# A change to a kernel

A Trainium2 kernel in raw Bass. Each change is traced through the code before it is run; then its result is given, and at the end why.

## The inputs

From the reference program:

~~~python
kernel_name = 'mk_adaln_d2_jaxref_r8_5ba522'
~~~

The reference program's inputs, by name, type and shape:

~~~text
L0_attn_x: float32 [2, 1024, 128]
L0_attn_w_qkv: float32 [384, 128]
L0_attn_b_qkv: float32 [384]
L0_attn_w_lepe: float32 [128, 1, 3]
L0_attn_b_lepe: float32 [128]
L0_ffn_wqkv: float32 [2, 128, 1536]
L0_ffn_q_scale: float32 [2, 64]
L0_ffn_k_scale: float32 [2, 64]
L0_ffn_wo: float32 [2, 512, 128]
L0_ffn_ln_g: float32 [2, 128]
L0_ffn_ln_b: float32 [2, 128]
L0_ffn_w1: float32 [2, 128, 682]
L0_ffn_b1: float32 [2, 682]
L0_ffn_w2: float32 [2, 341, 128]
L0_ffn_b2: float32 [2, 128]
L0_c: float32 [2, 128]
L0_wmod: float32 [128, 768]
L1_attn_Wq: float32 [128, 128]
L1_attn_bq: float32 [128]
L1_attn_Wk: float32 [128, 128]
L1_attn_bk: float32 [128]
L1_attn_Wv: float32 [128, 128]
L1_attn_bv: float32 [128]
L1_attn_gamma: float32 [128]
L1_attn_beta: float32 [128]
L1_ffn_Wg: float32 [4, 128, 4]
L1_ffn_bg: float32 [4, 4]
L1_ffn_W1: float32 [4, 128, 512]
L1_ffn_b1: float32 [4, 512]
L1_ffn_W2: float32 [4, 512, 128]
L1_ffn_b2: float32 [4, 128]
L1_c: float32 [2, 128]
L1_wmod: float32 [128, 768]
~~~

## The kernel

This version passes the check below. Parts that the changes do not touch are left out, as marked.

~~~python
from contextlib import ExitStack, contextmanager
import numpy as np
import concourse.bass as bass
import concourse.mybir as mybir
F32 = mybir.dt.float32
BF16 = mybir.dt.bfloat16
F32R = mybir.dt.float32r
ALU = mybir.AluOpType
ACT = mybir.ActivationFunctionType
AX = mybir.AxisListType
P = 128
BATCH, SEQ, DIM = 2, 1024, 128
TOK = BATCH * SEQ
CHUNK = 512
CHUNKS = TOK // CHUNK
TILES = TOK // P
SEQ_TILES = SEQ // P
EPS = 1e-5
HEADS, HEAD_DIM = 16, 8
# ... lines 20 to 22 left out
SPLIT_ROWS = 9 * HEAD_DIM
ROWS = SPLIT_ROWS + 2
RING = 3
DEPTH, W_HEADS, W_DIM, WINDOW, HID = 2, 8, 64, 64, 341
# ... lines 27 to 33 stand in the diff
HID_TILES = (128, 128, 85)
ROUNDS, EXPERTS, FF = 4, 4, 512
FF_TILES = FF // P
def high_part(dve, dst, src):
    return dve.tensor_copy(dst, src)
def low_part(dve, dst, src, high):
    return dve.tensor_tensor(dst, src, high.bitcast(F32), ALU.subtract)
def matmul_split(pe, out, w_high, w_low, x_high, x_low, start=True, stop=True):
    pe.matmul(out, w_high, x_high, start=start, stop=False)
    pe.matmul(out, w_high, x_low, start=False, stop=False)
    return pe.matmul(out, w_low, x_high, start=False, stop=stop)
def shape_constants():
# ... lines 46 to 69 left out
    scale = (base[None, :] ** power[:, None]).astype(f)
# ... lines 71 to 79 left out
    band = np.where((j >= q) & (j <= q + WINDOW), 0.0, MASKED).astype(f)
    first = np.where((np.arange(P)[:, None] < WINDOW) & (j < WINDOW), f(MASKED), band).astype(f)
    c["band"] = np.stack([np.tile(band, (1, 2)), np.tile(first, (1, 2))], 1)
# ... lines 83 to 86 left out
def sems(nc, *names):
    return [nc.alloc_semaphore(n) for n in names]
@contextmanager
def scope(nc):
    before = nc.snapshot_sems()
# ... lines 92 to 98 left out
def prologue(nc, k, A):
    PARTS = 6
    c_in, w_in, ident_in, loaded, silu, mods, exps, chain = sems(
# ... lines 102 to 104 left out
    with ctx:
# ... lines 106 to 110 left out
        block = ctx.enter_context(nc.Block())
        @block.sync
        def _(sp):
            sp.dma_start(k.c[:, :], A["c"]).then_inc(c_in, 16)
            for l in range(2):
                sp.dma_start(w[:, l, :], A[f"wmod{l}"]).then_inc(w_in, 16)
            sp.dma_start(k.ident[:, :], A["identity"]).then_inc(ident_in, 16)
            sp.dma_start(k.ones_mean[:, :], A["ones_mean"]).then_inc(loaded, 16)
            sp.wait_ge(loaded, 32)
        @block.scalar
        def _(act):
            act.dma_start(k.x[:, :], A["x"]).then_inc(loaded, 16)
            act.wait_ge(c_in, 16)
            act.activation(e[:, :], k.c[:, :], ACT.Exp, scale=-1.0).then_inc(exps, 1)
        @block.tensor
        def _(pe):
            pe.wait_ge(w_in, 32)
            pe.wait_ge(silu, 1)
            for l in range(2):
                for m in range(PARTS):
                    last = pe.matmul(ps[:, l, m, :], w[:, l, m * DIM:(m + 1) * DIM],
                                     s[:, l * BATCH:(l + 1) * BATCH], start=True, stop=True)
            last.then_inc(mods, 1)
        @block.vector
        def _(dve):
# ... lines 136 to 144 left out
            dve.tensor_tensor(s[:, :], k.c[:, :], e[:, :], ALU.mult).then_inc(silu, 1)
# ... lines 146 to 149 left out
            link(dve.tensor_scalar(t[:, :, :, :], t[:, :, :, :], -1.0, None, ALU.add))
            link(dve.tensor_tensor(k.mod[:, :, 2::3, :], k.mod[:, :, 2::3, :], t[:, :, :, :], ALU.mult))
            link(dve.tensor_scalar(k.mod[:, :, 2::3, :], k.mod[:, :, 2::3, :], 0.25, None, ALU.max))
            link(dve.tensor_tensor(k.mod[:, :, 2::3, :], k.mod[:, :, 2::3, :], t[:, :, :, :], ALU.mult))
# ... lines 154 to 160 stand in the diff
        d = ctx.enter_context(nc.sbuf_tensor(f"{tag}_centred_x", [P, TOK], F32))
        sq = ctx.enter_context(nc.sbuf_tensor(f"{tag}_square", [P, TOK], F32))
        dev = ctx.enter_context(nc.sbuf_tensor(f"{tag}_deviation", [P, TILES], F32))
        inv = ctx.enter_context(nc.sbuf_tensor(f"{tag}_inverse", [P, TILES], F32))
        at = [slice(c * CHUNK, (c + 1) * CHUNK) for c in range(CHUNKS)]
        tiles = [slice(4 * c, 4 * c + 4) for c in range(CHUNKS)]
# ... lines 167 to 172 stand in the diff
                pe.matmul(k.psum[:, c, :], k.ones_mean[:, :], src[:, at[c]], start=True, stop=True).then_inc(mean, 1)
            def variance(c):
                pe.wait_ge(squared, c + 1)
                if c >= 2:
                    pe.wait_ge(rooted, c - 1)
# ... lines 178 to 241 left out
class OperandRing:
    def __init__(self, nc, k, tag, ctx):
        def tiles(name):
            return [ctx.enter_context(nc.sbuf_tensor(f"{tag}_{name}{r}", [ROWS, GROUP, SEQ], BF16))
                    for r in range(RING)]
        self.parts = k.parts
        self.q, self.k = tiles("q_op"), tiles("k_op")
        self.loaded = sems(nc, *(f"{tag}_operands_loaded{r}" for r in range(RING)))
    def load(self, sp, unit):
# ... lines 251 to 258 left out
def project_heads(nc, k, tag, h, A, rotary, operands):
# ... lines 260 to 266 left out
    with ctx:
        def sb(name, shape, dt=F32):
            return ctx.enter_context(nc.sbuf_tensor(f"{tag}_{name}", shape, dt))
        w = sb("w", [P, 3 * DIM])
        bias = sb("b", [P, 3])
        val = sb("val", [P, NU, CHUNK])
        part = [sb(n, [P, 2, TOK], BF16) for n in ("hi", "mid", "lo")]
# ... lines 274 to 284 left out
        bank = [k.psum[:, i, :] for i in range(8)]
        cols = [slice(c * CHUNK, (c + 1) * CHUNK) for c in range(CHUNKS)]
# ... lines 287 to 290 left out
        block = ctx.enter_context(nc.Block())
# ... lines 292 to 346 left out
        def _(act):
# ... lines 348 to 363 left out
            def v_bias(c):
                act.wait_ge(v_ps, c + 1)
                act.activation((k.v_ch if rotary else vraw)[:, cols[c]], bank[4 + c % 2], ACT.Identity,
                               bias=bias[:, 2:3]).then_inc(v_done, 1)
# ... lines 368 to 441 left out
def attention(nc, k, tag, scale, causal, operands, pool_aside=None):
# ... lines 443 to 455 left out
    PB = 4
    ctx = ExitStack()
    with ctx:
        def sb(name, shape, dt=F32):
            return ctx.enter_context(nc.sbuf_tensor(f"{tag}_{name}", shape, dt))
        q_op, k_op, loaded = operands.q, operands.k, operands.loaded
# ... lines 462 to 507 left out
        block = ctx.enter_context(nc.Block())
# ... lines 509 to 540 left out
        def _(pe):
# ... lines 542 to 563 left out
            def score(it, r, s, j):
# ... lines 565 to 571 left out
            def values(it, r, s):
# ... lines 573 to 580 left out
                for j in range(GROUP):
                    out = out_bank[32 * j:32 * j + 32, :]
                    pr = probs[:, s % PB, j, :]
# ... lines 584 to 700 left out
        def _(pool):
# ... lines 702 to 720 left out
            def stage(it, r):
                src = k.v_tok[:, :, it, :].rearrange("p t (h c) -> p t h c", c=HEAD_DIM)
# ... lines 723 to 746 left out
class Lepe:
    def __init__(self, nc, k, A, ctx):
        self.loaded, self.taps_done = sems(nc, "taps_loaded", "taps_done")
        self.tap = ctx.enter_context(nc.sbuf_tensor("lepe_taps", [P, 4], F32))
        self.acc = ctx.enter_context(nc.sbuf_tensor("lepe", [P, BATCH, SEQ], F32))
        self.term = ctx.enter_context(nc.sbuf_tensor("lepe_term", [P, BATCH, SEQ], F32))
        self.v = k.v_ch[:, :].rearrange("p (b n) -> p b n", b=BATCH)
        self.source = A["lepe"]
# ... lines 755 to 760 left out
        for weight, dst, src in ((0, slice(1, SEQ), slice(0, SEQ - 1)), (2, slice(0, SEQ - 1), slice(1, SEQ))):
# ... lines 762 to 767 left out
def residual_attention(nc, k, tag, lepe):
# ... lines 769 to 771 left out
    with nc.Block() as block:
        @block.tensor
        def _(pe):
            for c in range(CHUNKS):
                b, t0 = c // 2, c % 2 * 4
                for t in range(4):
                    last = pe.transpose(k.psum[:, c, t * P:(t + 1) * P],
                                        k.att[:, t0 + t, b * GROUPS:(b + 1) * GROUPS, :].rearrange("p g c -> p (g c)"),
                                        k.ident[:, :])
                last.then_inc(turned, 1)
        @block.vector
        def _(dve):
# ... lines 784 to 787 left out
            for c in range(CHUNKS):
                b, at = c // 2, slice(c % 2 * CHUNK, (c % 2 + 1) * CHUNK)
                dve.wait_ge(turned, c + 1)
                dve.tensor_tensor(acc[:, b, at], acc[:, b, at], k.psum[:, c, :], ALU.add).then_inc(drained, 1)
# ... lines 792 to 794 left out
def windowed_layers(nc, k, A, part):
    with ExitStack() as ctx:
        def sb(name, shape, dt=F32):
            return ctx.enter_context(nc.sbuf_tensor(f"win_{name}", shape, dt))
# ... lines 799 to 801 left out
        s.w_high, s.w_low = sb("wqkv_high", [P, 3, INNER], F32R), sb("wqkv_low", [P, 3, INNER], F32R)
        s.wo = sb("wo", [P, PAIRS, DIM])
        s.w1 = sb("w1", [P, 2 * HID])
        s.w1_high, s.w1_low = sb("w1_high", [P, 2 * HID], F32R), sb("w1_low", [P, 2 * HID], F32R)
# ... lines 806 to 835 stand in the diff
                for b in range(BATCH):
                    at = slice(b * SEQ, (b + 1) * SEQ)
                    dve.scalar_tensor_tensor(k.x[:, at], s.y[:, at], part(0, 5)(b), k.x[:, at], ALU.mult, ALU.add)
LN_G, LN_B, B2, B1_A, B1_G, COLS = 0, 1, 2, 3, 6, 9
def shift_tokens(dve, s, done=None):
    half = DIM // 2
    y = s.y[:, :].rearrange("p (b n) -> p b n", b=BATCH)
    h = s.h[:, :].rearrange("p (b n) -> p b n", b=BATCH)
    dve.tensor_copy(h[0:half], y[0:half])
    dve.tensor_copy(h[half:P, :, 1:SEQ], y[half:P, :, 0:SEQ - 1])
    last = dve.memset(h[half:P, :, 0:1], 0.0)
# ... lines 847 to 897 stand in the diff
        def tok(i):
            return slice(i * P, (i + 1) * P)
        def heads(ap):
            return ap.rearrange("p (h d) -> p h d", h=W_HEADS)
        def pairs(ap):
            return ap.rearrange("p (j n) -> p j n", j=PAIRS)
        def shifts(i):
# ... lines 905 to 931 stand in the diff
                a = tok(i)
                pe.matmul(bank, s.h_high[:, a], s.w_high[:, which, :], start=True, stop=False)
                pe.matmul(bank, s.h_high[:, a], s.w_low[:, which, :], start=False, stop=False)
                return pe.matmul(bank, s.h_low[:, a], s.w_high[:, which, :], start=False, stop=True)
            def project_q(i):
                pe.wait_ge(h_low_done, 2 * (i // 4 + 1))
                if i:
                    pe.wait_ge(q_rotated, 3 * i)
                project(i, 0, q_bank).then_inc(q_ready, 1)
            def project_k(i):
                if i:
                    pe.wait_ge(k_rotated, 3 * i)
                project(i, 1, k_bank).then_inc(k_ready, 1)
            def project_v(i):
                if i:
                    pe.wait_ge(q_taken, i)
                project(i, 2, qv_bank).then_inc(v_ready, 1)
            def turn_q(i):
                pe.wait_ge(q_scaled, i + 1)
                pe.wait_ge(v_taken, i + 1)
                for j in range(PAIRS):
                    last = pe.transpose(qv_bank[:, j * P:(j + 1) * P], qk[:, i % Q_RING, 0, j * P:(j + 1) * P],
                                        k.ident[:, :])
# ... lines 955 to 962 stand in the diff
                    last = pe.transpose(ko_bank[:, j * P:(j + 1) * P], qk[:, i % Q_RING, 1, j * P:(j + 1) * P],
                                        k.ident[:, :])
                last.then_inc(k_turned, 1)
            def score(u):
                i, g = u // 2, u % 2
                if g == 0:
                    pe.wait_ge(q_taken, i + 1)
                    pe.wait_ge(k_passed, i + 1)
# ... lines 971 to 977 stand in the diff
                for j in range(2):
                    for e, w in ((0, 0), (1, 1), (0, 1), (1, 0)):
                        rows, at = slice(e * W_DIM, (e + 1) * W_DIM), slice(w * WINDOW, (w + 1) * WINDOW)
                        last = pe.matmul(s_banks[at, e, j, :], q_ch[rows, i % 2, 2 * g + j, at],
                                         k_ch[rows, i % K_RING, 2 * g + j, w * WINDOW:w * WINDOW + KEYS],
# ... lines 983 to 1053 stand in the diff
                at = slice(c * CHUNK, (c + 1) * CHUNK)
                act.activation(s.h_high[0:half, at], s.y[0:half, at], ACT.Copy).then_inc(h_high_done, 1)
                b0 = int(c % 2 == 0)
                lo, hi = c * CHUNK + b0, (c + 1) * CHUNK
                act.activation(s.h_high[half:P, lo:hi], s.y[half:P, lo - 1:hi - 1], ACT.Copy)\
                   .then_inc(h_high_done, 1)
            def square(i, which, bank, ready, reduced, done):
# ... lines 1061 to 1063 left out
                act.activation(sq[:, which, :], bank, ACT.Square).then_inc(done, 1)
            def root(c):
                act.wait_ge(q_reduced, 4 * c + 4)
                act.wait_ge(k_reduced, 4 * c + 4)
                at = stat[:, 4 * c:4 * c + 4, :, :]
                act.activation(at, at, ACT.Sqrt).then_inc(rooted, 1)
            def take_q(i):
                act.wait_ge(q_turned, i + 1)
                if i >= 2:
                    act.wait_ge(scored, 2 * (i - 2) + 2)
                act.activation(q_ch[:, i % 2, :, :], pairs(qv_bank), ACT.Copy).then_inc(q_taken, 1)
            def take_k(i):
# ... lines 1076 to 1083 stand in the diff
                act.wait_ge(v_ready, i + 1)
                if i >= V_RING:
# ... lines 1086 to 1132 stand in the diff
        def _(dve):
            def split_h(c):
                at = slice(c * CHUNK, (c + 1) * CHUNK)
                dve.wait_ge(h_high_done, 2 * c + 1)
                low_part(dve, s.h_low[0:half, at], s.y[0:half, at], s.h_high[0:half, at]).then_inc(h_low_done, 1)
                b0 = int(c % 2 == 0)
                lo, hi = c * CHUNK + b0, (c + 1) * CHUNK
                dve.wait_ge(h_high_done, 2 * c + 2)
                low_part(dve, s.h_low[half:P, lo:hi], s.y[half:P, lo - 1:hi - 1], s.h_high[half:P, lo:hi])\
                    .then_inc(h_low_done, 1)
# ... lines 1143 to 1161 stand in the diff
                dve.tensor_reduce(stat[:, i, which, :], heads(sq[:, which, :]), AX.X, ALU.add).then_inc(done, 1)
            def invert(c):
                dve.wait_ge(rooted, c + 1)
                at = stat[:, 4 * c:4 * c + 4, :, :]
# ... lines 1166 to 1192 stand in the diff
            for b in range(BATCH):
# ... lines 1194 to 1233 stand in the diff
                pool.tensor_tensor(at, at, part[:, which, :], ALU.add).then_inc(done, 1)
            def scale(i, which, added, done):
                pool.wait_ge(inverted, i // 4 + 1)
                pool.wait_ge(added, i + 1)
# ... lines 1238 to 1250 stand in the diff
        def _(act):
            act.wait_ge(s.weights_loaded, 16 * LAYER_WEIGHTS * (l + 1))
            act.activation(s.w1_high[:, :], s.w1[:, :], ACT.Copy).then_inc(high, 1)
        @block.vector
        def _(dve):
# ... lines 1256 to 1268 stand in the diff
                w, at = slice(first + i * P, first + i * P + m), slice(c * CHUNK, (c + 1) * CHUNK)
                return matmul_split(pe, k.psum[0:m, i if first == 0 else 3 + i, :], s.w1_high[:, w], s.w1_low[:, w],
                                    s.h_high[:, at], s.h_low[:, at])
            def up(c):
# ... lines 1273 to 1295 left out
        def _(act):
            for c in range(CHUNKS):
                for i, m in enumerate(HID_TILES):
# ... lines 1299 to 1301 left out
                    act.activation(gelu[0:m, c % 2, i, :], k.psum[0:m, 3 + i, :], ACT.Gelu,
                                   bias=s.cols[0:m, B1_G + i:B1_G + i + 1]).then_inc(gelu_done, 1)
        @block.vector
        def _(dve):
            def split_h(c):
                at = slice(c * CHUNK, (c + 1) * CHUNK)
                high_part(dve, s.h_high[:, at], s.h[:, at]).then_inc(high, 1)
                dve.wait_ge(high, c + 1)
                low_part(dve, s.h_low[:, at], s.h[:, at], s.h_high[:, at]).then_inc(split, 1)
# ... lines 1311 to 1329 left out
def add_heads(nc, k, tag, h, once):
    loaded = sems(nc, *(f"{tag}_z_loaded{c}" for c in range(CHUNKS)))
    once_loaded, cleared, same_done, z_done, turned = sems(nc, *(f"{tag}_{n}" for n in (
        "once_loaded", "z_cleared", "z_compared", "z_guarded", "z_turned")))
    with (nc.sbuf_tensor(f"{tag}_z_raw", [P, TILES, DIM], F32) as raw,
          nc.sbuf_tensor(f"{tag}_z_same", [P, TILES, DIM], F32) as same,
          nc.sbuf_tensor(f"{tag}_z_tok", [P, TILES, DIM], F32) as z, nc.Block() as block):
        tiles = [slice(4 * c, 4 * c + 4) for c in range(CHUNKS)]
        @block.sync
        def _(sp):
            rows = k.z.rearrange("b h (n q) d -> (b h n) (q d)", q=DIM // HEAD_DIM)
            rows = rows.rearrange("(t p) c -> p t c", p=P)
            for c in range(CHUNKS):
                sp.dma_start(raw[:, tiles[c], :], rows[:, tiles[c], :]).then_inc(loaded[c], 16)
            sp.dma_start(*once).then_inc(once_loaded, 16)
            sp.wait_ge(once_loaded, 16)
        @block.tensor
        def _(pe):
            for c in range(CHUNKS):
                pe.wait_ge(z_done, c + 1)
                for t in range(4):
                    last = pe.transpose(k.psum[:, c, t * P:(t + 1) * P], z[:, 4 * c + t, :], k.ident[:, :])
                last.then_inc(turned, 1)
# ... lines 1353 to 1368 left out
def causal_block(nc, k, A, part):
    with ExitStack() as a:
        k.v_ch = a.enter_context(nc.sbuf_tensor("v_ch1", [P, TOK], F32))
        k.v_tok = a.enter_context(nc.sbuf_tensor("v_tok1", [P, SEQ_TILES, UNITS, 32], F32))
# ... lines 1373 to 1382 left out
def experts(nc, k, A, part):
    with ExitStack() as ctx:
        def sb(name, shape, dt=F32):
            return ctx.enter_context(nc.sbuf_tensor(f"moe_{name}", shape, dt))
# ... lines 1387 to 1389 left out
        w1 = sb("w1", [P, EXPERTS, FF])
        w2 = sb("w2", [P, EXPERTS, FF_TILES, DIM])
# ... lines 1392 to 1411 left out
        ex = sb("exp", [P, TILES, EXPERTS])
# ... lines 1413 to 1416 left out
        total = sb("total", [P, TILES])
        cols = [slice(c * CHUNK, (c + 1) * CHUNK) for c in range(CHUNKS)]
# ... lines 1419 to 1423 left out
        loaded, first_high, w2_high_done = sems(nc, "moe_loaded", "moe_first_high", "moe_w2_high")
        with nc.Block() as block:
            @block.sync
            def _(sp):
                for dst, src in loads:
                    sp.dma_start(dst, src).then_inc(loaded, 16)
            @block.gpsimd
            def _(pool):
                pool.memset(rows[:, :, :], 0.0)
# ... lines 1433 to 1435 left out
            def _(dve):
                high_part(dve, cur_high[:, :], cur[:, :]).then_inc(first_high, 1)
                dve.wait_ge(loaded, 16 * len(loads))
                high_part(dve, w1_high[:, :, :], w1[:, :, :]).then_inc(first_high, 1)
                dve.wait_ge(first_high, 2)
                low_part(dve, cur_low[:, :], cur[:, :], cur_high[:, :])
                low_part(dve, w1_low[:, :, :], w1[:, :, :], w1_high[:, :, :])
            @block.gpsimd
            def _(pool):
                pool.wait_ge(loaded, 16 * len(loads))
                pool.tensor_copy(select[:, :, :], select32[:, :, :])
                pool.wait_ge(w2_high_done, 1)
                pool.tensor_tensor(w2_low[:, :, :, :], w2[:, :, :, :], w2_high[:, :, :, :].bitcast(F32), ALU.subtract)
            @block.scalar
            def _(act):
                act.wait_ge(loaded, 16 * len(loads))
                act.activation(w2_high[:, :, :, :], w2[:, :, :, :], ACT.Copy).then_inc(w2_high_done, 1)
        NSTEP = CHUNKS * EXPERTS
        BY_DVE = FF_TILES - 1
        with (nc.Fori(0, ROUNDS) as r,
# ... lines 1456 to 1521 left out
            def _(act):
# ... lines 1523 to 1532 left out
                for n in range(NSTEP):
# ... lines 1534 to 1537 left out
                    for f in range(FF_TILES):
                        act.wait_ge(up_done, FF_TILES * n + f + 1)
                        act.activation(hidden[:, n % 2, f, :], k.psum[:, f, :], ACT.Gelu_apprx_tanh,
                                       bias=b1[:, e, f:f + 1]).then_inc(gelu_done, 1)
# ... lines 1542 to 1638 left out
            def _(dve):
                for c in range(CHUNKS):
                    dve.scalar_tensor_tensor(k.x[:, cols[c]], cur[:, cols[c]], part(1, 5)(c * CHUNK // SEQ),
                                             k.x[:, cols[c]], ALU.mult, ALU.add)
def build(nc, A, out, stages="ABCD"):
    k = Core()
    k.A = A
    with ExitStack() as ctx:
        def sb(name, shape, dt=F32):
            return ctx.enter_context(nc.sbuf_tensor(name, shape, dt))
        k.x = sb("x_ch", [P, TOK])
        k.ident = sb("ident", [P, P])
# ... lines 1651 to 1655 left out
        k.psum = ctx.enter_context(nc.psum_tensor("psum", [P, 8, 512], F32))
# ... lines 1657 to 1660 left out
        def part(l, i):
            return lambda b: m[:, l, i, b:b + 1]
        if "A" in stages:
            with scope(nc), ExitStack() as a:
                k.v_ch = a.enter_context(nc.sbuf_tensor("v_ch0", [P, TOK], F32))
                k.v_tok = a.enter_context(nc.sbuf_tensor("v_tok0", [P, SEQ_TILES, UNITS, 32], F32))
# ... lines 1667 to 1687 left out
            def _(sp):
                sp.dma_start(out, k.x[:, :]).then_inc(stored, 16)
                sp.wait_ge(stored, 16)
def lay_out(inputs):
    i = {n: np.asarray(a) for n, a in inputs.items()}
    f = np.ascontiguousarray
    A = dict(shape_constants())
# ... lines 1695 to 1714 left out
    scales = np.stack([i["L0_ffn_q_scale"], i["L0_ffn_q_scale"][:, rot],
# ... lines 1716 to 1719 left out
    w2 = np.pad(i["L0_ffn_w2"], ((0, 0), (0, 3 * P - HID), (0, 0)))
    A["win_w2"] = f(w2.reshape(DEPTH, 3, P, DIM).transpose(0, 2, 1, 3))
    cols = np.zeros((DEPTH, P, COLS), np.float32)
# ... lines 1723 to 1733 left out
    A = {n[3:]: nc.dram_tensor(n, a.shape, mybir.dt.from_np(a.dtype), kind="ExternalInput").ap()
         for n, a in arrays.items()}
# ... lines 1736 to 1739 left out
~~~

## The check

Each version is built for the chip and then run in the instruction-level simulator with its race detector on. The run must end, and the outputs must be finite and agree with the reference within bounds. A version can fail by a data race, a semaphore race, a deadlock, NaN or inf, wrong values, a read of memory that it has not written, or a refusal by the build. The simulator fills memory that was never written with NaN and refuses most reads of bytes that still belong to an earlier tile.

## Change 1, to the kernel above

~~~diff
--- before.py
+++ after.py
@@ -27,7 +27,6 @@
 INNER = W_HEADS * W_DIM
 PAIRS = W_HEADS // 2
 QUAD = W_HEADS // 2
-V_COLS = W_DIM + 1
 QK_SCALE = 8.0
 KEYS = 2 * WINDOW
 MASKED = -1e37
@@ -154,7 +153,7 @@
             dve.wait_ge(ident_in, 16)
             dve.tensor_copy(k.ident_bf[:, :], k.ident[:, :])
 LN_SEMS = ("mean", "centred", "squared", "var", "rooted", "inverse", "spread", "scaled", "shifted")
-def layer_norm(nc, k, tag, src, dst, scale, shift, residual=None, names=sems):
+def layer_norm(nc, k, tag, src, dst, scale, shift, residual=None, names=sems, aside=None):
     mean, centred, squared, var, rooted, inverse, spread, scaled, shifted = names(nc, *(f"{tag}_{n}" for n in LN_SEMS))
     ctx = ExitStack()
     with ctx:
@@ -167,6 +166,8 @@
         var_bank = [k.psum[:, 4 + c % 2, 4 * c:4 * c + 4] for c in range(CHUNKS)]
         spread_bank = [k.psum[:, i, :] for i in (6, 7, 0, 1)]
         block = ctx.enter_context(nc.Block())
+        if aside:
+            block.gpsimd(aside)
         @block.tensor
         def _(pe):
             for c in range(CHUNKS):
@@ -806,30 +807,33 @@
         s.w2 = sb("w2", [P, 3, DIM])
         s.cols = sb("cols", [P, COLS])
         s.scales = sb("scales", [P, 4, W_DIM])
+        s.raw = sb("wqkv", [P, 3, INNER])
+        s.table = sb("table", [P, 4, SEQ_TILES, W_DIM])
         s.xpos = sb("xpos", [P, 4, SEQ_TILES, W_DIM])
         s.band32 = sb("band32", [P, 2, 2 * KEYS])
         s.band = sb("band", [P, 2, 2 * KEYS], BF16)
         once = [(s.band32[:, :, :], A["band"]), (s.xpos[:, :, :, :], A["xpos"])]
         loaded, s.weights_loaded = sems(nc, "win_constants_loaded", "layer_weights_loaded")
+        prologues = [LayerPrologue(nc, s, A, l) for l in range(DEPTH)]
         with nc.Block() as block:
             @block.sync
             def _(sp):
                 for dst, src in once:
                     sp.dma_start(dst, src).then_inc(loaded, 16)
-        layer_norm(nc, k, "ln1", k.x, s.y, part(0, 4), part(0, 3))
-        with nc.Block() as block:
-            @block.vector
-            def _(dve):
-                dve.wait_ge(loaded, 16 * len(once))
-                dve.tensor_copy(s.band[:, :, :], s.band32[:, :, :])
+                prologues[0].load(sp)
+        def constants_and_weights(pool):
+            pool.wait_ge(loaded, 16 * len(once))
+            pool.tensor_copy(s.band[:, :, :], s.band32[:, :, :])
+            prologues[0].prepare(pool)
+        layer_norm(nc, k, "ln1", k.x, s.y, part(0, 4), part(0, 3), aside=constants_and_weights)
         for l in range(DEPTH):
-            window_layer(nc, k, s, A, l)
+            window_layer(nc, k, s, prologues[l], l)
             with nc.sbuf_tensor(f"win_h{l}", [P, TOK], F32) as s.h:
                 ffn_start(nc, s, l)
                 with rearmed(nc, *(f"ln5{l}_{n}" for n in LN_SEMS)) as own:
                     layer_norm(nc, k, f"ln5{l}", s.h, s.h, lambda b: s.cols[:, LN_G:LN_G + 1],
                                lambda b: s.cols[:, LN_B:LN_B + 1], names=lambda nc, *names: own)
-                geglu(nc, k, s, l)
+                geglu(nc, k, s, l, prologues[l + 1] if l + 1 < DEPTH else None)
         with nc.Block() as block:
             @block.vector
             def _(dve):
@@ -847,51 +851,41 @@
     if done is not None:
         last.then_inc(done, 1)
 LAYER_WEIGHTS = 3
-def window_layer(nc, k, s, A, l):
+def window_layer(nc, k, s, prologue, l):
     LAG_V, LAG_T, LAG_S, LAG_O, LAG_Y = 4, 5, 6, 7, 8
     SLOTS = TILES + LAG_Y
     UNITS_W = 2 * TILES
     Q_RING, V_RING, K_RING = 6, 4, 3
     with (rearmed(nc, *(f"{n}_{l}" for n in (
-                  "win_wqkv_loaded", "win_scales_loaded", "win_cols_loaded", "win_w_high", "win_w_low", "win_h_high",
-                  "win_h_low", "win_folded", "win_cleared", "win_q_ready", "win_k_ready", "win_v_ready",
-                  "win_q_squared", "win_k_squared", "win_q_rotated", "win_k_rotated", "win_q_summed", "win_k_summed",
-                  "win_q_reduced", "win_k_reduced", "win_rooted", "win_floored", "win_inverted", "win_q_added",
-                  "win_k_added", "win_q_scaled", "win_k_scaled", "win_q_turned", "win_k_turned", "win_q_taken",
-                  "win_k_taken", "win_k_passed", "win_v_taken", "win_scored", "win_max", "win_less", "win_exp",
-                  "win_p_turned", "win_p_taken", "win_valued", "win_sum_inverse", "win_normed", "win_o_turned",
-                  "win_o_taken", "win_projected", "win_y_added")), *(f"win_v_shifted{r}_{l}" for r in range(V_RING))) as
-          (wqkv_in, scales_in, cols_in, w_high_done, w_low_done,
-           h_high_done, h_low_done, folded, cleared, q_ready, k_ready, v_ready,
-           q_squared, k_squared, q_rotated, k_rotated, q_half, k_half,
-           q_reduced, k_reduced, rooted, floored, inverted, q_added,
-           k_added, q_scaled, k_scaled, q_turned, k_turned, q_taken,
-           k_taken, k_passed, v_taken, scored, max_done,
-           less_done, exp_done, p_turned, p_taken, valued, sum_inverse, normed,
-           o_turned, o_taken, projected, y_added, *v_shifted),
+                  "win_h_high", "win_h_low", "win_cleared", "win_q_ready", "win_k_ready", "win_v_ready", "win_q_squared",
+                  "win_k_squared", "win_q_rotated", "win_k_rotated", "win_q_reduced", "win_k_reduced",
+                  "win_rooted", "win_floored", "win_inverted", "win_q_added", "win_k_added", "win_q_scaled",
+                  "win_k_scaled", "win_q_turned", "win_k_turned", "win_q_taken", "win_k_passed", "win_v_taken",
+                  "win_scored", "win_max", "win_exp", "win_summed", "win_sum_inverse", "win_normed",
+                  "win_p_turned", "win_p_taken", "win_valued", "win_o_taken", "win_projected", "win_y_added")), *(f"win_v_shifted{r}_{l}" for r in range(V_RING))) as
+          (h_high_done, h_low_done, cleared, q_ready, k_ready, v_ready, q_squared, k_squared, q_rotated, k_rotated,
+           q_reduced, k_reduced, rooted, floored, inverted, q_added, k_added, q_scaled, k_scaled, q_turned,
+           k_turned, q_taken, k_passed, v_taken, scored, max_done, exp_done, summed, sum_inverse, normed, p_turned,
+           p_taken, valued, o_taken, projected, y_added, *v_shifted),
           ExitStack() as ctx):
         def sb(name, shape, dt=F32):
             return ctx.enter_context(nc.sbuf_tensor(f"wl{l}_{name}", shape, dt))
-        raw = sb("raw", [P, 3, INNER])
-        table = sb("table", [P, 4, SEQ_TILES, W_DIM])
         qk = sb("qk", [P, Q_RING, 2, INNER])
         part = sb("part", [P, 2, INNER])
         sq = sb("sq", [P, 2, INNER])
         stat = sb("stat", [P, TILES, 2, W_HEADS])
         q_ch = sb("q_ch", [P, 2, PAIRS, P])
         k_ch = sb("k_ch", [P, K_RING, PAIRS, WINDOW + P])
-        v = sb("v", [P, V_RING, W_HEADS, V_COLS])
-        vs = sb("v_shift", [P, V_RING, W_HEADS, V_COLS])
+        v = sb("v", [P, V_RING, INNER])
+        vs = sb("v_shift", [P, V_RING, INNER])
         mx = sb("mx", [P, UNITS_W, QUAD])
-        sm = sb("sm", [P, 2, 2, 2, KEYS])
-        pr = sb("pr", [P, 2, 2, 2, KEYS])
+        pr = sb("pr", [P, 3, 2, 2, KEYS])
         pt = sb("pt", [P, 2, 2, 2, P])
-        ri = sb("ri", [P, UNITS_W, 2, 2])
-        o_tok = sb("o_tok", [P, 2, W_HEADS, W_DIM])
+        total = sb("total", [P, UNITS_W, QUAD])
         o_ch = sb("o_ch", [P, 2, PAIRS, P])
         s_banks = k.psum[:, 0:2, 0:2 * KEYS].rearrange("p e (j n) -> p e j n", j=2)
         p_bank = k.psum[:, 2, :].rearrange("p (j e n) -> p j e n", j=2, e=2)
-        o_bank = k.psum[:, 3, 0:QUAD * V_COLS].rearrange("p (j e n) -> p j e n", j=2, e=2)
+        o_bank = k.psum[:, 3, :].rearrange("p (j n) -> p j n", j=PAIRS)
         q_bank, k_bank, qv_bank, ko_bank = (k.psum[:, i, :] for i in (4, 5, 6, 7))
         half = DIM // 2
         block = ctx.enter_context(nc.Block())
@@ -905,27 +899,20 @@
             return 16 * (2 * (i // V_RING + 1) - int(i % V_RING == 0))
         @block.sync
         def _(sp):
-            sp.dma_start(raw[:, :, :], A["win_wqkv"][l]).then_inc(wqkv_in, 16)
-            sp.dma_start(s.scales[:, :, :], A["win_scales"][l]).then_inc(scales_in, 16)
-            sp.dma_start(s.cols[:, :], A["win_cols"][l]).then_inc(cols_in, 16)
-            for dst, src in ((s.wo[:, :, :], A["win_wo"][l]), (s.w1[:, :], A["win_w1"][l]),
-                             (s.w2[:, :, :], A["win_w2"][l])):
-                sp.dma_start(dst, src).then_inc(s.weights_loaded, 16)
-            sp.wait_ge(cleared, 3)
+            prologue.load_rest(sp)
             for i in range(TILES):
                 sp.wait_ge(v_taken, i + 1)
                 if i >= V_RING:
                     sp.wait_ge(valued, 2 * (i - V_RING) + 2)
-                sp.dma_start(vs[W_DIM:P, i % V_RING, :, :], v[0:W_DIM, i % V_RING, :, :])\
+                sp.dma_start(vs[W_DIM:P, i % V_RING, :], v[0:W_DIM, i % V_RING, :])\
                   .then_inc(v_shifted[i % V_RING], 16)
                 if i + 1 < TILES:
                     if i + 1 >= V_RING:
                         sp.wait_ge(valued, 2 * (i + 1 - V_RING) + 2)
-                    sp.dma_start(vs[0:W_DIM, (i + 1) % V_RING, :, :], v[W_DIM:P, i % V_RING, :, :])\
+                    sp.dma_start(vs[0:W_DIM, (i + 1) % V_RING, :], v[W_DIM:P, i % V_RING, :])\
                       .then_inc(v_shifted[(i + 1) % V_RING], 16)
             for i in range(TILES - V_RING, TILES):
                 sp.wait_ge(v_shifted[i % V_RING], shifts(i))
-            sp.wait_ge(cols_in, 16)
         @block.tensor
         def _(pe):
             def project(i, which, bank):
@@ -955,8 +942,8 @@
                 last.then_inc(q_turned, 1)
             def turn_k(i):
                 pe.wait_ge(k_scaled, i + 1)
-                if i >= 3:
-                    pe.wait_ge(y_added, i - 2)
+                if i >= 4:
+                    pe.wait_ge(y_added, i - 3)
                 elif i:
                     pe.wait_ge(k_passed, i)
                 for j in range(PAIRS):
@@ -971,7 +958,7 @@
                     if i:
                         pe.wait_ge(k_passed, i)
                 if u:
-                    pe.wait_ge(less_done, u)
+                    pe.wait_ge(exp_done, QUAD * u)
                 for e in range(2):
                     pe.matmul(k.psum[:, e, 0:2 * KEYS], k.ident_bf[:, :], s.band[:, int(i % SEQ_TILES == 0), :],
                               start=True, stop=False, skip_group_check=True)
@@ -983,71 +970,61 @@
                                          start=False, stop=True, skip_group_check=True)
                 last.then_inc(scored, 1)
             def turn_p(u):
-                pe.wait_ge(exp_done, u + 1)
+                pe.wait_ge(normed, u + 1)
                 if u:
                     pe.wait_ge(p_taken, u)
                 for j in range(2):
                     for e in range(2):
-                        last = pe.transpose(p_bank[:, j, e, :], pr[:, u % 2, e, j, :], k.ident[:, :])
+                        last = pe.transpose(p_bank[:, j, e, :], pr[:, u % 3, e, j, :], k.ident[:, :])
                 last.then_inc(p_turned, 1)
             def values(u):
                 i, g = u // 2, u % 2
                 pe.wait_ge(p_taken, u + 1)
-                pe.wait_ge(v_shifted[i % V_RING], shifts(i))
-                if u:
-                    pe.wait_ge(normed, u)
+                if g == 0:
+                    pe.wait_ge(v_shifted[i % V_RING], shifts(i))
+                    if i:
+                        pe.wait_ge(o_taken, i)
                 for j in range(2):
-                    for e in range(2):
-                        for w, source in ((0, vs), (1, v)):
-                            at = slice(w * WINDOW, (w + 1) * WINDOW)
-                            last = pe.matmul(o_bank[at, j, e, :], pt[:, u % 2, j, e, at],
-                                             source[:, i % V_RING, 4 * g + 2 * j + e, :], start=True, stop=True,
-                                             skip_group_check=True)
+                    for w, source in ((0, vs), (1, v)):
+                        for e in range(2):
+                            at, d = slice(w * WINDOW, (w + 1) * WINDOW), slice(e * W_DIM, (e + 1) * W_DIM)
+                            h = 4 * g + 2 * j + e
+                            last = pe.matmul(o_bank[d, 2 * g + j, at], source[:, i % V_RING, h * W_DIM:(h + 1) * W_DIM],
+                                             pt[:, u % 2, j, e, at], start=True, stop=True, skip_group_check=True)
                 last.then_inc(valued, 1)
-            def turn_o(i):
-                pe.wait_ge(normed, 2 * i + 2)
-                if i + 2 < TILES:
-                    pe.wait_ge(k_passed, i + 3)
-                elif i:
-                    pe.wait_ge(y_added, i)
-                for j in range(PAIRS):
-                    last = pe.transpose(ko_bank[:, j * P:(j + 1) * P],
-                                        o_tok[:, i % 2, 2 * j:2 * j + 2, :].rearrange("p h d -> p (h d)"),
-                                        k.ident[:, :])
-                last.then_inc(o_turned, 1)
             def project_o(i):
                 pe.wait_ge(o_taken, i + 1)
+                pe.wait_ge(k_passed, min(i + 4, TILES))
                 for j in range(PAIRS):
                     last = pe.matmul(ko_bank[:, 0:P], s.wo[:, j, :], o_ch[:, i % 2, j, :],
                                      start=j == 0, stop=j == PAIRS - 1)
                 last.then_inc(projected, 1)
-            pe.wait_ge(w_low_done, 1)
             pe.wait_ge(s.weights_loaded, 16 * LAYER_WEIGHTS * (l + 1))
+            pe.wait_ge(cleared, 1)
             for n in range(SLOTS):
-                if LAG_Y <= n:
-                    project_o(n - LAG_Y)
                 if LAG_T <= n < TILES + LAG_T:
                     turn_q(n - LAG_T)
                     turn_k(n - LAG_T)
-                if LAG_S <= n < TILES + LAG_S:
-                    score(2 * (n - LAG_S) + 1)
                 if n < TILES:
                     project_q(n)
                 if LAG_S <= n < TILES + LAG_S:
-                    turn_p(2 * (n - LAG_S))
+                    score(2 * (n - LAG_S) + 1)
+                if LAG_O <= n < TILES + LAG_O:
+                    turn_p(2 * (n - LAG_O) + 1)
                 if n < TILES:
                     project_k(n)
+                if LAG_Y <= n:
+                    project_o(n - LAG_Y)
                 if LAG_O <= n < TILES + LAG_O:
-                    values(2 * (n - LAG_O) + 1)
+                    values(2 * (n - LAG_O))
                 if LAG_T <= n < TILES + LAG_T:
                     score(2 * (n - LAG_T))
                 if LAG_V <= n < TILES + LAG_V:
                     project_v(n - LAG_V)
                 if LAG_S <= n < TILES + LAG_S:
-                    turn_p(2 * (n - LAG_S) + 1)
-                    values(2 * (n - LAG_S))
+                    turn_p(2 * (n - LAG_S))
                 if LAG_O <= n < TILES + LAG_O:
-                    turn_o(n - LAG_O)
+                    values(2 * (n - LAG_O) + 1)
         @block.scalar
         def _(act):
             def split_h(c):
@@ -1076,8 +1053,7 @@
                 act.wait_ge(k_turned, i + 1)
                 if i >= 2:
                     act.wait_ge(scored, 2 * (i - 2) + 2)
-                act.activation(k_ch[:, i % K_RING, :, WINDOW:WINDOW + P], pairs(ko_bank), ACT.Copy)\
-                   .then_inc(k_taken, 1)
+                act.activation(k_ch[:, i % K_RING, :, WINDOW:WINDOW + P], pairs(ko_bank), ACT.Copy)
                 act.activation(k_ch[:, (i + 1) % K_RING, :, 0:WINDOW], pairs(ko_bank)[:, :, P - WINDOW:P], ACT.Copy)\
                    .then_inc(k_passed, 1)
             def take_v(i):
@@ -1086,47 +1062,48 @@
                     act.wait_ge(valued, 2 * (i - V_RING) + 2)
                     for done in (i - V_RING, i - V_RING + 1):
                         act.wait_ge(v_shifted[done % V_RING], shifts(done))
-                act.activation(v[:, i % V_RING, :, 0:W_DIM], heads(qv_bank), ACT.Copy).then_inc(v_taken, 1)
+                act.activation(v[:, i % V_RING, :], qv_bank, ACT.Copy).then_inc(v_taken, 1)
             def exp(u):
-                act.wait_ge(less_done, u + 1)
-                if u >= 2:
-                    act.wait_ge(p_turned, u - 1)
-                act.activation(pr[:, u % 2, :, :, :], sm[:, u % 2, :, :, :], ACT.Exp).then_inc(exp_done, 1)
+                act.wait_ge(max_done, u + 1)
+                if u >= 3:
+                    act.wait_ge(p_turned, u - 2)
+                for e in range(2):
+                    for j in range(2):
+                        act.activation(pr[:, u % 3, e, j, :], s_banks[:, e, j, :], ACT.Exp,
+                                       bias=mx[:, u, 2 * e + j:2 * e + j + 1]).then_inc(exp_done, 1)
             def take_p(u):
                 act.wait_ge(p_turned, u + 1)
                 if u >= 2:
                     act.wait_ge(valued, u - 1)
                 act.activation(pt[:, u % 2, :, :, :], p_bank, ACT.Copy).then_inc(p_taken, 1)
             def take_o(i):
-                act.wait_ge(o_turned, i + 1)
+                act.wait_ge(valued, 2 * i + 2)
                 if i >= 2:
                     act.wait_ge(projected, i - 1)
-                act.activation(o_ch[:, i % 2, :, :], pairs(ko_bank), ACT.Copy).then_inc(o_taken, 1)
+                act.activation(o_ch[:, i % 2, :, :], o_bank, ACT.Copy).then_inc(o_taken, 1)
             split_h(0)
-            act.wait_ge(wqkv_in, 16)
-            act.activation(s.w_high[:, :, :], raw[:, :, :], ACT.Copy).then_inc(w_high_done, 1)
-            for c in range(1, CHUNKS):
-                split_h(c)
-            act.wait_ge(cleared, 3)
             for n in range(SLOTS):
                 if n % 4 == 0 and 4 <= n < TILES + 4:
                     root(n // 4 - 1)
+                if 1 <= n < CHUNKS:
+                    split_h(n)
                 if LAG_T <= n < TILES + LAG_T:
                     take_q(n - LAG_T)
                     take_k(n - LAG_T)
                 if n < TILES:
                     square(n, 0, q_bank, q_ready, q_reduced, q_squared)
                 if LAG_S <= n < TILES + LAG_S:
-                    take_p(2 * (n - LAG_S))
                     exp(2 * (n - LAG_S) + 1)
+                if LAG_O <= n < TILES + LAG_O:
+                    take_p(2 * (n - LAG_O) + 1)
                 if n < TILES:
                     square(n, 1, k_bank, k_ready, k_reduced, k_squared)
+                if LAG_T <= n < TILES + LAG_T:
+                    exp(2 * (n - LAG_T))
                 if LAG_V <= n < TILES + LAG_V:
                     take_v(n - LAG_V)
                 if LAG_S <= n < TILES + LAG_S:
-                    take_p(2 * (n - LAG_S) + 1)
-                if LAG_T <= n < TILES + LAG_T:
-                    exp(2 * (n - LAG_T))
+                    take_p(2 * (n - LAG_S))
                 if LAG_O <= n < TILES + LAG_O:
                     take_o(n - LAG_O)
         @block.vector
@@ -1143,19 +1120,17 @@
             def rotate(i, which, bank, squared, added, turned, done):
                 t, src = i % SEQ_TILES, heads(bank)
                 dve.wait_ge(squared, i + 1)
-                if i == 0:
-                    dve.wait_ge(folded, 2 * which + 2)
                 if i >= Q_RING:
                     dve.wait_ge(turned, i - Q_RING + 1)
                 dve.tensor_tensor(heads(qk[:, i % Q_RING, which, :]), src,
-                                  table[:, 2 * which, t, :].unsqueeze(1).broadcast_to([P, W_HEADS, W_DIM]),
+                                  s.table[:, 2 * which, t, :].unsqueeze(1).broadcast_to([P, W_HEADS, W_DIM]),
                                   ALU.mult).then_inc(done, 1)
                 if i:
                     dve.wait_ge(added, i)
                 h = W_DIM // 2
                 for a, b in ((0, h), (h, 0)):
                     dve.tensor_tensor(heads(part[:, which, :])[:, :, a:a + h], src[:, :, b:b + h],
-                                      table[:, 2 * which + 1, t, a:a + h].unsqueeze(1).broadcast_to([P, W_HEADS, h]),
+                                      s.table[:, 2 * which + 1, t, a:a + h].unsqueeze(1).broadcast_to([P, W_HEADS, h]),
                                       ALU.mult).then_inc(done, 1)
             def reduce(i, which, squared, done):
                 dve.wait_ge(squared, i + 1)
@@ -1166,27 +1141,17 @@
                 dve.tensor_scalar(at, at, 1e-12, None, ALU.max).then_inc(floored, 1)
                 dve.wait_ge(floored, c + 1)
                 dve.reciprocal(at, at).then_inc(inverted, 1)
-            def less_max(u):
+            def row_max(u):
                 dve.wait_ge(scored, u + 1)
-                dve.tensor_reduce(mx[:, u, :].rearrange("p (e j) -> p e j", e=2), s_banks, AX.X, ALU.max)\
+                dve.tensor_reduce(mx[:, u, :].rearrange("p (e j) -> p e j", e=2), s_banks, AX.X, ALU.max, negate=True)\
                    .then_inc(max_done, 1)
-                dve.wait_ge(max_done, u + 1)
-                if u >= 2:
-                    dve.wait_ge(exp_done, u - 1)
-                dve.tensor_tensor(sm[:, u % 2, :, :, :], s_banks,
-                                  mx[:, u, :].rearrange("p (e j) -> p e j", e=2).unsqueeze(3)
-                                  .broadcast_to([P, 2, 2, KEYS]), ALU.subtract).then_inc(less_done, 1)
-            def normalise(u):
-                i, g = u // 2, u % 2
-                dve.wait_ge(valued, u + 1)
-                dve.reciprocal(ri[:, u, :, :], o_bank[:, :, :, W_DIM]).then_inc(sum_inverse, 1)
-                dve.wait_ge(sum_inverse, u + 1)
-                if i >= 2 and g == 0:
-                    dve.wait_ge(o_turned, i - 1)
-                dve.tensor_tensor(o_tok[:, i % 2, 4 * g:4 * g + 4, :].rearrange("p (j e) d -> p j e d", e=2),
-                                  o_bank[:, :, :, 0:W_DIM],
-                                  ri[:, u, :, :].unsqueeze(3).broadcast_to([P, 2, 2, W_DIM]), ALU.mult)\
-                   .then_inc(normed, 1)
+            def row_sum(u):
+                dve.wait_ge(exp_done, QUAD * (u + 1))
+                at = total[:, u, :]
+                dve.tensor_reduce(at.rearrange("p (e j) -> p e j", e=2), pr[:, u % 3, :, :, :], AX.X, ALU.add)\
+                   .then_inc(summed, 1)
+                dve.wait_ge(summed, u + 1)
+                dve.reciprocal(at, at).then_inc(sum_inverse, 1)
             def add_y(i):
                 dve.wait_ge(projected, i + 1)
                 dve.tensor_tensor(s.y[:, tok(i)], s.y[:, tok(i)], ko_bank[:, 0:P], ALU.add).then_inc(y_added, 1)
@@ -1194,40 +1159,32 @@
                 for t in (s.h_high, s.h_low):
                     dve.memset(t[half:P, b * SEQ:b * SEQ + 1].bitcast(F32), 0.0)
             split_h(0)
-            dve.wait_ge(w_high_done, 1)
-            low_part(dve, s.w_low[:, :, :], raw[:, :, :], s.w_high[:, :, :]).then_inc(w_low_done, 1)
-            for c in range(1, CHUNKS):
-                split_h(c)
+            dve.memset(k_ch[:, 0, :, 0:WINDOW], 0.0)
+            dve.memset(vs[0:W_DIM, 0, :], 0.0).then_inc(cleared, 1)
             for n in range(SLOTS):
-                if LAG_Y <= n:
-                    add_y(n - LAG_Y)
+                if 1 <= n < CHUNKS:
+                    split_h(n)
                 if LAG_S <= n < TILES + LAG_S:
-                    less_max(2 * (n - LAG_S) + 1)
+                    row_max(2 * (n - LAG_S) + 1)
                 if n % 4 == 0 and 4 <= n < TILES + 4:
                     invert(n // 4 - 1)
                 if n < TILES:
                     rotate(n, 0, q_bank, q_squared, q_added, q_turned, q_rotated)
-                if LAG_O <= n < TILES + LAG_O:
-                    normalise(2 * (n - LAG_O) + 1)
+                if LAG_S <= n < TILES + LAG_S:
+                    row_sum(2 * (n - LAG_S))
                 if n < TILES:
                     reduce(n, 0, q_squared, q_reduced)
                     rotate(n, 1, k_bank, k_squared, k_added, k_turned, k_rotated)
                 if LAG_T <= n < TILES + LAG_T:
-                    less_max(2 * (n - LAG_T))
+                    row_max(2 * (n - LAG_T))
+                if LAG_Y <= n:
+                    add_y(n - LAG_Y)
+                if LAG_S <= n < TILES + LAG_S:
+                    row_sum(2 * (n - LAG_S) + 1)
                 if n < TILES:
                     reduce(n, 1, k_squared, k_reduced)
-                if LAG_S <= n < TILES + LAG_S:
-                    normalise(2 * (n - LAG_S))
         @block.gpsimd
         def _(pool):
-            pool.wait_ge(scales_in, 16)
-            for a in range(4):
-                pool.tensor_tensor(table[:, a, :, :], s.xpos[:, a, :, :],
-                                   s.scales[:, a, :].unsqueeze(1).broadcast_to([P, SEQ_TILES, W_DIM]), ALU.mult)\
-                    .then_inc(folded, 1)
-            pool.memset(k_ch[:, 0, :, 0:WINDOW], 0.0).then_inc(cleared, 1)
-            pool.memset(vs[0:W_DIM, 0, :, :], 0.0).then_inc(cleared, 1)
-            pool.memset(v[:, :, :, W_DIM:V_COLS], 1.0).then_inc(cleared, 1)
             def add(i, which, rotated, done):
                 pool.wait_ge(rotated, 3 * i + 3)
                 at = qk[:, i % Q_RING, which, :]
@@ -1238,13 +1195,49 @@
                 at = heads(qk[:, i % Q_RING, which, :])
                 pool.tensor_tensor(at, at, stat[:, i, which, :].unsqueeze(2).broadcast_to([P, W_HEADS, W_DIM]),
                                    ALU.mult).then_inc(done, 1)
-            for n in range(TILES + LAG_V):
-                if LAG_V <= n:
+            def divide(u):
+                pool.wait_ge(sum_inverse, u + 1)
+                at = pr[:, u % 3, :, :, :].rearrange("p e j n -> p (e j) n")
+                pool.tensor_tensor(at, at, total[:, u, :].unsqueeze(2).broadcast_to([P, QUAD, KEYS]), ALU.mult)\
+                    .then_inc(normed, 1)
+            for n in range(TILES + LAG_S):
+                if LAG_V <= n < TILES + LAG_V:
                     scale(n - LAG_V, 0, q_added, q_scaled)
                     scale(n - LAG_V, 1, k_added, k_scaled)
                 if n < TILES:
                     add(n, 0, q_rotated, q_added)
+                if LAG_S <= n:
+                    divide(2 * (n - LAG_S))
+                if n < TILES:
                     add(n, 1, k_rotated, k_added)
+                if LAG_S <= n:
+                    divide(2 * (n - LAG_S) + 1)
+class LayerPrologue:
+    def __init__(self, nc, s, A, l):
+        self.s, self.A, self.l = s, A, l
+        self.wqkv_in, self.scales_in, self.cols_in, self.high = sems(
+            nc, *(f"next_{n}_{l}" for n in ("wqkv_loaded", "scales_loaded", "cols_loaded", "w_high")))
+    def load(self, sp):
+        s, A, l = self.s, self.A, self.l
+        sp.dma_start(s.raw[:, :, :], A["win_wqkv"][l]).then_inc(self.wqkv_in, 16)
+        sp.dma_start(s.scales[:, :, :], A["win_scales"][l]).then_inc(self.scales_in, 16)
+    def load_rest(self, sp):
+        s, A, l = self.s, self.A, self.l
+        sp.dma_start(s.cols[:, :], A["win_cols"][l]).then_inc(self.cols_in, 16)
+        for dst, src in ((s.wo[:, :, :], A["win_wo"][l]), (s.w1[:, :], A["win_w1"][l]),
+                         (s.w2[:, :, :], A["win_w2"][l])):
+            sp.dma_start(dst, src).then_inc(s.weights_loaded, 16)
+        sp.wait_ge(self.cols_in, 16)
+    def prepare(self, pool):
+        s = self.s
+        pool.wait_ge(self.wqkv_in, 16)
+        pool.tensor_copy(s.w_high[:, :, :], s.raw[:, :, :]).then_inc(self.high, 1)
+        pool.wait_ge(self.high, 1)
+        low_part(pool, s.w_low[:, :, :], s.raw[:, :, :], s.w_high[:, :, :])
+        pool.wait_ge(self.scales_in, 16)
+        for a in range(4):
+            pool.tensor_tensor(s.table[:, a, :, :], s.xpos[:, a, :, :],
+                               s.scales[:, a, :].unsqueeze(1).broadcast_to([P, SEQ_TILES, W_DIM]), ALU.mult)
 def ffn_start(nc, s, l):
     with rearmed(nc, f"w1_high_{l}") as (high,), nc.Block() as block:
         @block.scalar
@@ -1256,13 +1249,20 @@
             shift_tokens(dve, s)
             dve.wait_ge(high, 1)
             low_part(dve, s.w1_low[:, :], s.w1[:, :], s.w1_high[:, :])
-def geglu(nc, k, s, l):
+def geglu(nc, k, s, l, upcoming):
     NT = len(HID_TILES)
     with (rearmed(nc, *(f"ffn_{n}_{l}" for n in ("h_high", "h_split", "a", "g", "gelu", "gated", "out", "added"))) as
           (high, split, a_ready, g_ready, gelu_done, gated, out_ready, added),
           nc.sbuf_tensor(f"ffn_gelu_x{l}", [P, 2, NT, CHUNK], F32) as gelu,
           nc.sbuf_tensor(f"ffn_hidden{l}", [P, 2, NT, CHUNK], F32) as hid,
           nc.Block() as block):
+        if upcoming:
+            @block.sync
+            def _(sp):
+                upcoming.load(sp)
+            @block.gpsimd
+            def _(pool):
+                upcoming.prepare(pool)
         @block.tensor
         def _(pe):
             def up_product(c, i, m, first):
~~~

### Trace

**Step 1. Hunks in the diff's order.**
- `V_COLS` goes, and with it the ones column of `v`.
- `layer_norm` gains `aside`, which runs on gpsimd in its block.
- `windowed_layers` makes `s.raw` and `s.table` persistent. A `LayerPrologue` per layer loads and prepares the weights, layer 0 beside ln1 and layer 1 inside `geglu`.
- `window_layer` gets a new semaphore list. `sm`, `ri` and `o_tok` go, `pr` becomes a ring of 3, `total` is new, and `o_bank` becomes channel-major in bank 3.
- sync: the `cols`, `wo`, `w1` and `w2` loads move to `load_rest`, and the `cleared` wait goes.
- tensor: `turn_k` waits `y_added >= i - 3` from i = 4. `score` waits on `exp_done`, `turn_p` on `normed`. `values` writes transposed output. `turn_o` is removed, and `project_o` gains a `k_passed` wait.
- scalar: `exp` reads `s_banks` directly with bias `mx`. `take_o` reads `o_bank`.
- vector: `row_max` and `row_sum` replace `less_max` and `normalise`. The memsets move here.
- gpsimd: `divide` normalises `pr`. The folding moves to `prepare`.
- `geglu` takes `upcoming`.

**Step 2. Are the prologue's bytes written before they are read?**
`constants_and_weights` waits `loaded >= 32`, which covers `band32` and `xpos`. `prepare` then waits `wqkv_in`, writes `w_high`, waits `self.high`, writes `w_low`, waits `scales_in`, and writes `s.table`. Every operand is in SBUF, so gpsimd may touch them all.
The readers sit in the later block of `window_layer`. Layer 1's copy is written in `geglu` of layer 0, after that layer's window block has closed. `raw` adds 6 KiB and `table` 8 KiB per partition for longer, while `sm` and the per-layer copies go; the total cannot be formed from the printed lines. Whether the hidden part of `layer_norm` or `geglu` already has a gpsimd body is also left out.

**Step 3. Slot order, for deadlock.**
In slot n PE issues: turn_q/turn_k(n-5), project_q(n), score(2n-11), turn_p(2n-13), project_k(n), project_o(n-8), values(2n-14), score(2n-10), project_v(n-4), turn_p(2n-12), values(2n-13).
At n = 10, score(9) waits `exp_done >= 36`, meaning exp(8), which ACT issued in slot 9. row_max(9) opens DVE's slot 10 and feeds exp(9). row_sum(8) needs exp(8); divide(8) follows, then turn_p(8), then take_p(8). turn_p(7) needs divide(7) from Pool's slot 9. project_o(2) needs `k_passed >= 6`, from take_k(5) in ACT's slot 10. Each wait points to an earlier slot or to an earlier place in the chain, so no cycle appears.

**Step 4. The `pr` ring of 3.**
exp(u) waits `p_turned >= u - 2`, so turn_p(u-3), the last reader of that slot, is done. At u = 10 that is turn_p(7), which PE issues in slot 10 ahead of score(10). row_sum(u) waits four exps per unit, divide waits `sum_inverse`, and turn_p waits `normed`. The chain is fully linked.

**Step 5. Banks 0 to 3.**
Is bank 0/1 rewritten under exp? score(u) waits `exp_done >= 4u`, and exp(u-1) itself followed row_max(u-1), so both readers are finished. In bank 2, turn_p(u) waits `p_taken >= u`.
In bank 3, values with g = 0 waits `o_taken >= i`. The Trainium skill says `first_mm` clears bits and not data over a bank and quadrant; each values matmul is a complete product, so nothing accumulated is lost. The output is 64 partitions at 0 or 64, from `v` slices of 64 columns, with contraction 128. These shapes are legal.

**Step 6. Cleared bytes.**
DVE memsets `k_ch[:, 0, :, 0:WINDOW]` and `vs[0:W_DIM, 0, :]` and increments `cleared`; PE waits it before slot 0. sync's first DMA into `vs[0]` covers partitions 64 to 127, disjoint from the memset. Slot 0's low half is next written for tile 4, behind `valued >= 2`, which follows the PE wait. ACT reaches `k_ch` only through `k_turned`, also after that wait.

**Step 7. Bank 7, `ko_bank`, in the steady part.**
It has four users: turn_k writes, take_k reads, project_o writes, add_y reads. At n = 12, turn_k(7) waits `y_added >= 4`, so add_y(3) has read the result of project_o(3) from slot 11. project_o(4) then waits `k_passed >= 8`, so take_k(7) is done. Both directions are linked there.

**Step 8. Bank 7 in the tail: what replaces `turn_o`'s wait?**
The removed `turn_o` had `elif i: pe.wait_ge(y_added, i)` for the last tiles. turn_k last runs in slot 20, as turn_k(15) waiting `y_added >= 12`. From slot 21 project_o has only
`pe.wait_ge(o_taken, i + 1)` and `pe.wait_ge(k_passed, min(i + 4, TILES))`.
- Slot 21, project_o(13) against add_y(12): turn_p(29) comes before it on PE and needs divide(29), hence row_sum(29). DVE issues that in slot 20 after add_y(12), and the Trainium skill gives VectorE a strict FIFO queue. An indirect link exists.
- Slot 22, project_o(14) against add_y(13): turn_p(31) needs row_sum(31), issued in DVE's slot 21 after add_y(13). Linked the same way.
- Slot 23, project_o(15) against add_y(14): PE has no turn_p here, since 23 < TILES + LAG_O = 23 is false. DVE's slot 22 holds add_y(14) alone, because row_sum needs n < 22.

**Step 9. Can any other path order add_y(14) before project_o(15)?**
`o_taken >= 16` comes from take_o(15), which waits `valued >= 32` and `projected >= 14`. values(31) waits `p_taken >= 32`; take_p(31) waits turn_p(31), which PE issued before project_o(14). add_y(14) starts only after project_o(14) increments `projected` to 15. None of these waits depends on `y_added >= 15`, and no printed line waits for it. `k_passed >= 16` was met in slot 20.
So the DVE read of `ko_bank[:, 0:P]` in add_y(14) and the PE write of the same columns in project_o(15) are unordered. The values matmuls and take_o make an overlap unlikely in time, but they are no dependency on DVE. The Trainium skill describes TensorE writing a bank and quadrant while VectorE reads it as a collision error.

**Step 10. Remaining places, briefly.**
`o_ch` is guarded by `projected >= i - 1`, and `pt` by `valued >= u - 1`. In `qv_bank`, turn_q waits `v_taken` and project_v waits `q_taken`. `mx` with `negate=True` used as the exp bias gives exp(s - max), if the flag negates the result; the Trainium skill does not say.

**Step 11. Weighing.**
The one fault found is in the last slot of each window layer: project_o(15) writes bank 7 with nothing placing it after add_y(14). The missing order holds on every run, so a check of ordering should report it already in layer 0, before any output is compared. The forecast is a data race on PSUM bank 7.

Verdict before the run: it fails with a data race (chance of passing: 7 in 100).

### Result

The version failed with a data race.

~~~text
PsumBankConflict: PSUM bank conflict (core 0): PE WRITE(psum) and the earlier DVE READ(psum) both use PSUM bank 7, partitions 0-31, and nothing orders them: the earlier instruction is DVE instruction #681 and engine PE is only synchronized with DVE instructions through #680.
Prior Instruction I-7897 : DVE TensorTensor wait:S[win_projected_0]>=15 out=[dt.float32@win_y_set+1792:[[2048, 128], [1, 128]]] in=[dt.float32@win_y_set+1792:[[2048, 128], [1, 128]], dt.float32@psum_set+3584:[[4096, 128], [1, 128]]] op=AluOpType.add  update:S[win_y_added_0]++1
Current Instruction I-6769 :  PE Matmult wait:S[win_k_passed_0]>=16 out=[dt.float32@psum_set+3584:[[4096, 128], [1, 128]]] in=[dt.float32@wl0_o_ch_set+512:[[1024, 128], [1, 128]], dt.float32@win_wo_set:[[512, 128], [1, 128]]] start_tensor_calc=True stop_tensor_calc=False tile_size=(128, 128) tile_position=(0, 0) 
~~~

## Trying a fix

Step 9 found this pair: DVE #681, waiting `win_projected_0>=15`, is `add_y(14)`; the PE Matmult, waiting `win_k_passed_0>=16`, opens `project_o(15)` on bank 7. PE knows DVE only through #680. `project_o` itself must wait for the previous `add_y`, replacing the removed `turn_o` guard.

~~~diff
--- before.py
+++ after.py
@@ -996,4 +996,6 @@
                 pe.wait_ge(o_taken, i + 1)
                 pe.wait_ge(k_passed, min(i + 4, TILES))
+                if i:
+                    pe.wait_ge(y_added, i)
                 for j in range(PAIRS):
                     last = pe.matmul(ko_bank[:, 0:P], s.wo[:, j, :], o_ch[:, i % 2, j, :],
~~~

For i = 15 the wait needs 15 increments, the last from `add_y(14)`, so its read precedes the matmul. `project_o(n - 8)` waits for `add_y(n - 9)` from DVE's slot n - 1, which depends on no later PE work, so no cycle should form. The other printed rings show no similar gap. The first run stopped before outputs were compared, so wrong values or a fault in layer 1 or `geglu` remain the main risk. Chance of passing: 87 in 100.

The patched version passed the check.

The run confirms, in the simulator and not on a chip, that the patched version builds, is ordered and agrees with the reference. The patch cures the fault. For tiles 1 to 12 `turn_k(i + 3)` has already waited `y_added >= i`, and tiles 13 and 14 were ordered indirectly, so only `project_o(15)` gains new order. It gives up just that possible overlap with `add_y(14)`, and no part of the change.

## Why change 1 failed

The deciding rule, from the message and the Trainium skill's PSUM page, is that two engines on one bank and quadrant must be ordered. Before the change `turn_o(15)` took `elif i: pe.wait_ge(y_added, i)`, that is 15, and PE issued it before `project_o(15)`. On a chip an overlap would raise a collision and corrupt data; whether these two overlap in time is not run.

The trace in hindsight. The forecast of a data race was right. Steps 8 and 9 decided it, and both hold: no `turn_p` in slot 23, `add_y(14)` alone in DVE's slot 22, and no path from `y_added >= 15` to `project_o(15)`. Step 11 also placed the report in layer 0, as it came. Step 2 left the space total and any hidden gpsimd body open, and step 10 left `negate=True` conditional; that the patched version passes shows that none of these three makes it fail, in the build and the simulator only. Step 9's "unlikely in time" was not measured.

To carry over. When a change removes an instruction that shared a PSUM bank, list the waits that went with it and test the last loop trips, where the neighbours that gave an indirect order have stopped running.
